# A change to a kernel

A Trainium2 kernel in raw Bass. Each change is traced through the code before it is run; then its result is given, and at the end why.

## The inputs

From the reference program:

~~~python
kernel_name = 'mk_adaln_attn_ffn_d1_seqx_r8_e214e0'
~~~

The reference program's inputs, by name, type and shape:

~~~text
x: float32 [8, 128, 512]
itok_B_0_7: int32 [8]
itok_B_0_23: int32 [8]
L0_cond_W: float32 [512, 512]
L0_cond_Wr: float32 [8, 512]
L0_cond_A: float32 [8, 16, 512]
L0_cond_B: float32 [8, 512, 16]
L0_attn_up_w: float32 [128, 512]
L0_attn_gate_w: float32 [128, 512]
L0_attn_local_point: float32 [128]
L0_attn_local_approx_output: float32 [512, 128]
L0_attn_fuse_weight: float32 [512, 128, 6]
L0_attn_discount_factor: float32 [6]
L0_attn_ffn_gate_w: float32 [1248, 512]
L0_attn_ffn_up_w: float32 [1248, 512]
L0_attn_ffn_down_w: float32 [512, 1248]
L0_cond2_W: float32 [512, 512]
L0_cond2_b: float32 [512]
L0_cond2_lora_As: float32 [32, 512, 16]
L0_cond2_lora_Bs: float32 [32, 16, 512]
L0_ffn_w1: float32 [1376, 512]
L0_ffn_w3: float32 [1376, 512]
L0_ffn_w2: float32 [512, 1376]
L0_ffn_lora_A1: float32 [16, 512]
L0_ffn_lora_B1: float32 [1376, 16]
L0_ffn_lora_A3: float32 [16, 512]
L0_ffn_lora_B3: float32 [1376, 16]
L0_ffn_lora_A2: float32 [16, 1376]
L0_ffn_lora_B2: float32 [512, 16]
~~~

## The kernel

This version passes the check below. Parts that the changes do not touch are left out, as marked.

~~~python
from contextlib import ExitStack
import concourse.bass as bass
from concourse import mybir
ALU = mybir.AluOpType
ACT = mybir.ActivationFunctionType
AX = mybir.AxisListType
F32 = mybir.dt.float32
F32R = mybir.dt.float32r
I32 = mybir.dt.int32
BF16 = mybir.dt.bfloat16
P = 128
BATCH, SEQ, D = 8, 128, 512
# ... lines 13 to 16 left out
KC = D // P
EXPERTS, RANK = 8, 16
# ... lines 19 to 32 left out
P_FFN = P_AP + 1 + ORDERS
PHASES = (((0, 5), (5, 5)), ((0, 6), (6, 5)))
CLASSIC = (0, 2)
RING = 4
WARM = 39
KS = 96
LO_A = slice(64, 96)
LO_B = slice(32, 64)
SU_LOADS = 6
S2_B = 3 * D
KB = TILES * RANK
TOP, BOTTOM = slice(0, KB), slice(KB, 2 * KB)
S_WR = 0
S_LP = S_WR + KC * EXPERTS
S_B2 = S_LP + 1
S_DISC = S_B2 + KC
S_REV = S_DISC + ORDERS
S_IOTA = S_REV + EXPERTS
S_MASK = S_IOTA + EXPERTS
S_ID = S_MASK + TILES
S_COLS = S_ID + P
FIRST = ([("x", 0, 0), ("w", 0, 0)] + [("x", 0, c) for c in range(1, KC)]
         + [("w", 0, 1), ("x", 1, 0), ("x", 1, 1), ("w", 0, 2), ("x", 1, 2), ("x", 1, 3), ("w", 0, 3)])
OUTPUTS = ([(0, c, slice(0, N), KC + c) for c in range(KC)] + [(1, c, slice(0, N), c) for c in range(KC - 1)]
           + [(1, KC - 1, slice(0, N // 2), KC - 1), (1, KC - 1, slice(N // 2, N), KC)])
SLOT = [p % RING for p in range(P_FFN)]
P_CHUNK, P_HALF, P_FULL = ([], []), [], []
for _s in range(2):
    for _ph, (_c0, _n) in enumerate(PHASES[_s]):
        for _i in range(_n):
            P_CHUNK[_s].append(len(SLOT))
# ... lines 64 to 70 stand in the diff
    if _s == 0:
        P_S13 = len(SLOT)
        P_S2 = P_S13 + 1
        P_W2 = P_S2 + 4
        SLOT += [3, 0, 1, 2, 3, 0, 1, 2, 3]
PIECES = len(SLOT)
PLANE = 7 * 256
PART1 = (slice(0, 256), slice(1536, 1792))
PART2 = (slice(256, 1792), slice(0, 1536))
RAW1 = (slice(0, 256), slice(2816, 3072))
RAW2 = (slice(512, 2048), slice(1024, 2560))
RAWS = {"A11": (0, 2816), "A21": (256, 2560), "A12": (512, 2304), "A22": (768, 2048)}
SUMS = {"S1": 1024, "S2": 1280, "S3": 1536, "S4": 1792}
OPERAND = {"A11": (0, 1536), "A12": (256, 1280), "A22": (512, 1024),
           "S1": (768, 0), "S2": (1024, 256), "S3": (1280, 512), "S4": (1536, 768)}
B11, B21, B22, T1, T2, T3, T4 = range(7)
B12 = T4
BANK_A, BANK_B, BANK_C, BANK_E = (2, 4), (3, 5), 1, 0
PASS = ((0, 2, 3, 1), (0, 4, 5, 1))
def x_count(h, c):
    return KC * h + c + 1
def place(s, c):
    for ph, (c0, n) in enumerate(PHASES[s]):
        if c0 <= c < c0 + n:
            return ph, c - c0, n
def build(nc, x, ids_b, slot_ids, small, pieces, lora_a, lora_b, stk_up, out):
    with ExitStack() as ctx:
        def sb(name, shape, dt=F32):
            return ctx.enter_context(nc.sbuf_tensor(name, shape, dt))
        def sem(name):
            return ctx.enter_context(nc.semaphore(name))
# ... lines 102 to 108 stand in the diff
        HF2 = [nc.alloc_sbuf_tensor_at(f"HF2{g}", [P, 2, N], F32, offset=G_AT + g * SLOT_BYTES) for g in (5, 7, 9, 11)]
        X = sb("X", [P, HALVES, KC, N])
        WU = sb("WU", [P, 2, 2, PLANE], F32R)
        DW = sb("DW", [P, 2, 2, N], F32R)
        raw = sb("raw", [P, 6, N])
        T = sb("T", [P, 8, N])
        ga_raw = sb("ga_raw", [P, BATCH * KC * RANK])
        sm = sb("sm", [P, S_COLS])
        idb = sb("idb", [P, BATCH], I32)
        idf = sb("idf", [P, BATCH])
        slot_i = sb("slot_i", [1, BATCH], I32)
        slot_f = sb("slot_f", [1, 3, BATCH])
        slot_ok = sb("slot_ok", [1, BATCH], I32)
        WR = sb("WR", [P, KC, 2, EXPERTS], F32R)
        warm = sb("warm", [P, P], BF16)
        unused = sb("unused", [P, 1])
        coef = sb("coef", [P, ORDERS])
        lang = sb("lang", [P, BATCH, EXPERTS])
        S13 = sb("S13", [KS, D], F32R)
        S2 = sb("S2", [KS, 4 * D], F32R)
        SU = sb("SU", [KS, 4 * P], F32R)
        su_raw = sb("su_raw", [KS, 4 * P])
        lg = sb("lg", [P, BATCH, EXPERTS])
        lg2 = sb("lg2", [P, BATCH, EXPERTS])
        eq = sb("eq", [P, 2, BATCH, EXPERTS])
        one1 = sb("one1", [P, BATCH, EXPERTS])
        one2 = sb("one2", [P, BATCH, EXPERTS])
        col = sb("col", [P, 8, BATCH])
        PS = ctx.enter_context(nc.psum_tensor("PS", [P, 8, N], F32))
        PB = [PS[:, i, :] for i in range(8)]
        raw_flat = raw[:].rearrange("p a n -> p (a n)")
        wu_flat = WU[:].rearrange("p a b n -> p (a b n)")
        def wu_at(k):
            return wu_flat[:, k:k + 2 * N].rearrange("p (b n) -> p b n", b=2)
        XS = [[HT[:, T2 + k // 2, k % 2] for k in range(KC)], [G[:, KC + k] for k in range(KC)]]
        CW = [G[:, k] for k in range(KC)]
        CA, CB, UPW, GATEW = G[:, 8], G[:, 9], DW[:, 0], DW[:, 1]
        GATED = [G[:, 10], G[:, 11]]
        APW = [wu_at(2 * N * m) for m in range(ORDERS + 1)]
        TERM = [[G[:, 2 * m + h] if m < ORDERS else DW[:, h] for m in range(ORDERS + 1)] for h in range(HALVES)]
        H = [[HT[:, (B11, B21)[c // 2], c % 2] for c in range(KC)], [HT[:, (B12, B22)[c // 2], c % 2] for c in range(KC)]]
        XS2 = [[HT[:, T1 + k // 2, k % 2] for k in range(KC)], [HT[:, T3, 0], HT[:, T3, 1], G[:, 10], G[:, 11]]]
        W2 = [G[:, 2 * k] for k in range(KC)]
        A2S = G[:, 8]
        B2S = DW
        MASKED = [wu_at(0), wu_at(2 * N)]
        gb_raw = T[:, 6:8, :]
        LT = T[0:2 * EXPERTS, 6:8, :]
        HFQ = [{B11: HF[:, 0, 0:2], B21: HF[:, 0, 2:4], B12: HF[:, 1, 0:2], B22: HF[:, 1, 2:4]},
               {B11: HF2[0][:], B21: HF2[1][:], B12: HF2[2][:], B22: HF2[3][:]}]
        LOGITS, LOWB, GATEST = (0, 2), (1, 6), (2, 0)
        LOGITST = LOGITS[0]
        BASE1 = ((3, 7, 4, 5), (0, 1, 2, 3))
        UPB, GATEB = (4, 6), (5, 7)
        APB = ((0, 1, 2, 3), (4, 5, 6, 7))
# ... lines 164 to 169 stand in the diff
        ids_in = sem("ids_in")
        slots_in = sem("slots_in")
        raw_in = [sem(f"raw_in{s}") for s in range(RING)]
        lora_a_in, lora_b_in = sem("lora_a_in"), sem("lora_b_in")
        su_in = sem("su_in")
        out_done = sem("out_done")
        warm_ready = sem("warm_ready")
        logits_t_done = sem("logits_t_done")
        logits_done = sem("logits_done")
        low_done = sem("low_done")
        gates_t_done = sem("gates_t_done")
        base_done = sem("base_done")
        upgate_done = sem("upgate_done")
        order_done = sem("order_done")
        approx_done = sem("approx_done")
        p1_done, p2_done, p3_done, p4_done = sem("p1_done"), sem("p2_done"), sem("p3_done"), sem("p4_done")
        p5_done, p6_done, p7_done = sem("p5_done"), sem("p6_done"), sem("p7_done")
        classic_done = sem("classic_done")
        half_read = sem("half_read")
        pass_done = sem("pass_done")
        down1_done, down2_done = sem("down1_done"), sem("down2_done")
        merge_done = sem("merge_done")
        hi_first = sem("hi_first")
        stacked_low = sem("stacked_low")
        hi_w = sem("hi_w")
        hi_x = sem("hi_x")
        hi_wr = sem("hi_wr")
        hi_low = sem("hi_low")
        hi_base = sem("hi_base")
# ... lines 199 to 201 left out
        silu = [sem("silu0"), sem("silu1")]
        copied_ab, copied_bc, copied_e = sem("copied_ab"), sem("copied_bc"), sem("copied_e")
# ... lines 204 to 219 left out
        base_ready = sem("base_ready")
# ... lines 221 to 238 left out
        merged = sem("merged")
# ... lines 240 to 243 left out
        def raw_slot(p):
            k = (0, 1, 4, 5)[SLOT[p]]
            return raw[:, k, :]
        def raw_count(p):
            return 16 * SLOT[:p + 1].count(SLOT[p])
        def before_in_slot(p):
            return max(q for q in range(p) if SLOT[q] == SLOT[p])
# ... lines 251 to 259 left out
        def fast(s, c):
            return c if s == 0 else C1 + c - CLASSIC[1]
        def unit(s, c):
            return C1 * s + c
        def merge_of(c):
            return c if c < 6 else 12 + (c - 6)
        MERGE_HALF, MERGE_FULL = 6, 17
        def par(s, c):
            return place(s, c)[1] % 2
        def wu_set(s, c):
            return (par(s, c) + s) % 2
        def wu_prior(s, c):
            ph, i, _ = place(s, c)
            return c - 2 if i >= 2 or place(s, c - 1)[1] % 2 == 1 else (c - 1 if i == 0 else c - 3)
        def g_pair(s, c, part):
            i = place(s, c)[1]
            return G[:, 2 * i:2 * i + 2, part, :]
        def g_of(s, c, h):
            return G[:, 2 * place(s, c)[1] + h]
        def full_w(s, j):
            return DW[:, j] if j < 2 else wu_at(2 * PLANE * (1 - s) + 2 * N * (j - 2))
        block = ctx.enter_context(nc.Block())
        @block.sync
        def _(sp):
            for kind, h, c in FIRST:
                if kind == "x":
                    sp.dma_start(X[:, h, c, :], x[h, c]).then_inc(x_in[h][c], 16)
                else:
                    sp.dma_start(raw_slot(P_CW + c), pieces[P_CW + c]).then_inc(raw_in[SLOT[P_CW + c]], 16)
            for p in range(RING, PIECES):
                sp.wait_ge(w_ready, before_in_slot(p) + 1)
                sp.dma_start(raw_slot(p), pieces[p]).then_inc(raw_in[SLOT[p]], 16)
            for n, (h, c, cols, _) in enumerate(OUTPUTS):
                sp.wait_ge(out_ready, n + 1)
                sp.dma_start(out[h, c, :, cols], X[:, h, c, cols]).then_inc(out_done, 16)
            sp.wait_ge(out_done, 16 * len(OUTPUTS))
        @block.gpsimd
        def _(pool):
# ... lines 298 to 308 stand in the diff
                for row in (b % TILES * RANK, KB + b % TILES * RANK):
                    pool.dma_start(gb_raw[row:row + RANK, b // TILES, :], lora_b[s]).then_inc(lora_b_in, 16)
            for q in range(1, SU_LOADS):
                pool.wait_ge(su_ready, q)
                pool.dma_start(su_raw[:], stk_up[q]).then_inc(su_in, 16)
        @block.scalar
        def _(act):
            def copy(o, i):
                return nc.scalar.activation(o, i, ACT.Copy)
            def x_hi(h, c):
                act.wait_ge(x_in[h][c], 16)
                copy(XS[h][c][:, 0, :], X[:, h, c, :]).then_inc(hi_x, 1)
            def w_hi(p, dst):
                act.wait_ge(raw_in[SLOT[p]], raw_count(p))
                copy(dst[:, 0, :], raw_slot(p)).then_inc(hi_w, 1)
            def gate_low(h):
                act.wait_ge(low_mul, h + 1)
                copy(GATED[h][:, 0, :], T[:, 2 + h, :]).then_inc(hi_low, 1)
            def base_hi(h, c):
                act.wait_ge(base_done, KC * h + c + 1)
                hi = copy(H[h][c][:, 0, :], PB[BASE1[h][c]][:])
                if h == 0:
                    hi = copy(HF[:, 0, c, :], PB[BASE1[h][c]][:])
                hi.then_inc(hi_base, 1)
            act.wait_ge(warm_ready, 1)
            nc.scalar.activation(unused[:], warm[:, 0:1], ACT.Exp)
            for kind, h, c in FIRST:
                if kind == "x":
                    x_hi(h, c)
# ... lines 338 to 363 left out
            for m in range(ORDERS + 1):
                p = P_AP + m
                act.wait_ge(raw_in[SLOT[p]], raw_count(p))
# ... lines 367 to 390 left out
            def part1_hi(s, c, free, n):
                act.wait_ge(free, n)
                p = P_CHUNK[s][c]
                if s == 0:
                    act.wait_ge(raw_in[SLOT[p]], raw_count(p))
                else:
                    act.wait_ge(merged, merge_of(c) + 1)
                k = par(s, c)
                copy(WU[:, wu_set(s, c), 0, PART1[k]], raw_flat[:, RAW1[k]]).then_inc(hi_w, 1)
            def part2_hi(s, c, free, n):
                act.wait_ge(free, n)
                act.wait_ge(sums_done, fast(s, c) + 1)
                k = par(s, c)
                copy(WU[:, wu_set(s, c), 0, PART2[k]], raw_flat[:, RAW2[k]]).then_inc(hi_w, 1)
            def half_hi(s, q):
# ... lines 406 to 408 left out
                if s == 0:
                    act.wait_ge(raw_in[SLOT[p]], raw_count(p))
                else:
                    act.wait_ge(merged, MERGE_HALF + q + 1)
                copy(DW[:, q % 2, 0, :], raw_slot(p)).then_inc(hi_w, 1)
            def full_hi(s, j):
                if j == 0:
                    act.wait_ge(half_read, (5, 11)[s])
                if j == 2:
                    act.wait_ge(p4_done, fast(s, (8, 9)[s]) + 1)
                p = P_FULL[s] + j
                if s == 0:
                    act.wait_ge(raw_in[SLOT[p]], raw_count(p))
                else:
                    act.wait_ge(merged, MERGE_FULL + j + 1)
                copy(full_w(s, j)[:, 0, :], raw_slot(p)).then_inc(hi_w, 1)
            def copy_ab(s, c, free, n):
                k = par(s, c)
                act.wait_ge(free, n)
                act.wait_ge(p1_done, fast(s, c) + 1)
                copy(PB[BANK_B[k]], PB[BANK_A[k]]).then_inc(copied_ab, 1)
            def copy_bc(s, c, free, n):
                act.wait_ge(free, n)
                act.wait_ge(p6_done, fast(s, c) + 1)
                copy(PB[BANK_C], PB[BANK_B[par(s, c)]]).then_inc(copied_bc, 1)
            def copy_e(s, c):
                if fast(s, c):
                    act.wait_ge(added_d, fast(s, c))
                act.wait_ge(p5_done, fast(s, c) + 1)
                copy(T[:, 4, :], PB[BANK_E]).then_inc(copied_e, 1)
            def silu_of(s, c, h, done, n, bank):
                act.wait_ge(done, n)
                if unit(s, c):
                    act.wait_ge(g_mul[h], unit(s, c))
                nc.scalar.activation(T[:, h, :], PB[bank], ACT.Silu).then_inc(silu[h], 1)
            def fast_silu(s, c, h):
                k = par(s, c)
                silu_of(s, c, h, (p2_done, p3_done)[h], fast(s, c) + 1, (BANK_A, BANK_B)[h][k])
            def g_hi(s, c):
                for h in range(HALVES):
                    act.wait_ge(g_mul[h], unit(s, c) + 1)
                copy(g_pair(s, c, 0), T[:, 2:4, :]).then_inc(hi_g, 1)
            def steady(s, c):
                part1_hi(s, c + 1, p4_done, fast(s, wu_prior(s, c + 1)) + 1)
                copy_bc(s, c, g_mul[0], unit(s, c))
                g_hi(s, c - 1)
                copy_e(s, c)
                part2_hi(s, c + 1, p4_done, fast(s, wu_prior(s, c + 1)) + 1)
                fast_silu(s, c, 0)
                copy_ab(s, c + 1, silu[1], unit(s, c - 1) + 1)
                fast_silu(s, c, 1)
            def su_hi(q):
                act.wait_ge(su_in, 16 * (q + 1))
                if q:
                    act.wait_ge(merge_done, merge_of(2 * q - 1) + 1)
                copy(SU[:], su_raw[:]).then_inc(hi_su, 1)
# ... lines 465 to 517 left out
            act.wait_ge(raw_in[SLOT[P_S13]], raw_count(P_S13))
            copy(S13[:], raw_slot(P_S13)[0:KS]).then_inc(hi_w, 1)
            for k in range(4):
                act.wait_ge(raw_in[SLOT[P_S2 + k]], raw_count(P_S2 + k))
                copy(S2[:, k * D:(k + 1) * D], raw_slot(P_S2 + k)[0:KS]).then_inc(hi_w, 1)
# ... lines 523 to 558 left out
            act.wait_ge(merged, 1)
# ... lines 560 to 567 left out
            act.wait_ge(merged, 2)
# ... lines 569 to 577 left out
            copy_ab(1, 2, g_mul[1], unit(1, 0) + 1)
# ... lines 579 to 584 left out
            copy_bc(1, 2, g_mul[1], unit(1, 1) + 1)
# ... lines 586 to 588 left out
            copy_ab(1, 3, g_mul[0], unit(1, 1) + 1)
# ... lines 590 to 595 left out
            copy_bc(1, 5, g_mul[0], unit(1, 5))
# ... lines 597 to 604 left out
            part1_hi(1, 6, p4_done, fast(1, 4) + 1)
            part2_hi(1, 6, p4_done, fast(1, 4) + 1)
            copy_ab(1, 6, pass_added, 8 + 3)
            su_hi(4)
            part1_hi(1, 7, p4_done, fast(1, 5) + 1)
            copy_bc(1, 6, pass_added, 8 + 8)
            copy_e(1, 6)
            part2_hi(1, 7, p4_done, fast(1, 5) + 1)
# ... lines 613 to 620 left out
            copy_bc(1, 10, g_mul[0], unit(1, 10))
# ... lines 622 to 631 left out
        def _(dve):
# ... lines 633 to 686 left out
            def base_lo(h, c):
                dve.wait_ge(hi_base, KC * h + c + 1)
                lo(H[h][c][:, 1, :], PB[BASE1[h][c]][:], H[h][c][:, 0, :]).then_inc(base_ready, 1)
# ... lines 690 to 774 left out
            def sums(s, c):
                p = P_CHUNK[s][c]
                if s == 0:
                    for k in range(2):
                        dve.wait_ge(raw_in[SLOT[p + k]], raw_count(p + k))
                else:
                    dve.wait_ge(merged, merge_of(c) + 1)
                if fast(s, c):
# ... lines 783 to 788 left out
                V.tensor_tensor(sum_at("S2"), sum_at("S1"), raws(s, c, "A11"), ALU.subtract).then_inc(dve_step, 1)
                dve.wait_ge(dve_step, n + 3)
                V.tensor_tensor(sum_at("S4"), raws(s, c, "A12"), sum_at("S2"), ALU.subtract).then_inc(sums_done, 1)
# ... lines 792 to 802 left out
            def full_lo(s, j):
                w_lo(P_FULL[s] + j, full_w(s, j))
            def add_b(s, c):
                bank = PB[BANK_B[par(s, c)]]
                dve.wait_ge(copied_bc, fast(s, c) + 1)
                dve.wait_ge(copied_e, fast(s, c) + 1)
                V.tensor_tensor(bank, bank, T[:, 4, :], ALU.add).then_inc(added_b, 1)
            def add_d(s, c):
                dve.wait_ge(p7_done, fast(s, c) + 1)
                V.tensor_tensor(T[:, 5, :], PB[BANK_C], T[:, 4, :], ALU.add).then_inc(added_d, 1)
            def mul0(s, c):
                dve.wait_ge(p4_done, fast(s, c) + 1)
                dve.wait_ge(silu[0], unit(s, c) + 1)
                V.tensor_tensor(T[:, 2, :], PB[BANK_C], T[:, 0, :], ALU.mult).then_inc(g_mul[0], 1)
            def mul1(s, c):
                dve.wait_ge(added_d, fast(s, c) + 1)
                dve.wait_ge(silu[1], unit(s, c) + 1)
                V.tensor_tensor(T[:, 3, :], T[:, 5, :], T[:, 1, :], ALU.mult).then_inc(g_mul[1], 1)
            def g_lo(s, c):
                dve.wait_ge(hi_g, unit(s, c) + 1)
                lo(g_pair(s, c, 1), T[:, 2:4, :], g_pair(s, c, 0)).then_inc(g_ready, 1)
            def steady(s, c):
                mul0(s, c - 1)
                if s and c % 2 == 0:
                    su_lo(c // 2 + 1)
                sums(s, c + 1)
                part1_lo(s, c + 1)
                g_lo(s, c - 1)
                add_b(s, c)
                add_d(s, c)
                part2_lo(s, c + 1)
            def pass_add(s, ph):
                for n, bank in enumerate(PASS[ph]):
                    o, h = 2 * ph + n // 2, n % 2
                    dve.wait_ge(pass_done, 8 * s + 4 * ph + n + 1)
                    V.tensor_tensor(X[:, h, o, :], PB[bank], X[:, h, o, :], ALU.add).then_inc(pass_added, 1)
            def su_lo(q):
                dve.wait_ge(hi_su, q + 1)
                V.tensor_tensor(SU[LO_B], su_raw[LO_B], f32(SU[LO_B]), ALU.subtract).then_inc(su_ready, 1)
            def merge_chunk(c):
                p = P_CHUNK[1][c]
                for k in range(2):
                    dve.wait_ge(raw_in[SLOT[p + k]], raw_count(p + k))
                dve.wait_ge(merge_done, merge_of(c) + 1)
                at = 0 if par(1, c) == 0 else 2048
                dst = raw_flat[:, at:at + 2 * N]
                update = PS[:, 6:8, :].rearrange("p b n -> p (b n)")
                V.scalar_tensor_tensor(dst, update, SCALING, dst, ALU.mult, ALU.add).then_inc(merged, 1)
            def merge_piece(p, n, bank):
                dve.wait_ge(raw_in[SLOT[p]], raw_count(p))
                dve.wait_ge(merge_done, n + 1)
                V.scalar_tensor_tensor(raw_slot(p), PB[bank], SCALING, raw_slot(p), ALU.mult, ALU.add).then_inc(merged, 1)
# ... lines 855 to 861 stand in the diff
            steps[0] += 2
            q1 = HFQ[0]
            dve.wait_ge(dve_step, steps[0])
            t_add(q1[B11], q1[B12], q1[B11])
            t_add(T[:, 6:8, :], q1[B22], q1[B12])
            dve.wait_ge(t_made, 1)
            t_add(q1[B22], q1[B22], q1[B11])
            dve.wait_ge(t_made, 3)
            t_add(q1[B21], q1[B21], q1[B22])
            t_lo(T1, q1[B11], 1)
            dve.wait_ge(t_made, 4)
            t_lo(T4, q1[B21], 2)
            t_lo(T2, q1[B22], 3)
            t_lo(T3, T[:, 6:8, :], 4)
            sums(0, 0)
            part1_lo(0, 0)
            part2_lo(0, 0)
            for h in range(HALVES):
                for c in range(KC):
                    dve.wait_ge(approx_done, KC * h + c + 1)
                    V.tensor_tensor(X[:, h, c, :], PB[APB[h][c]][:], X[:, h, c, :], ALU.add).then_inc(res_added, 1)
            sums(0, 1)
            part1_lo(0, 1)
            add_b(0, 0)
            add_d(0, 0)
            part2_lo(0, 1)
            mul1(0, 0)
            for c in range(1, 4):
                steady(0, c)
# ... lines 891 to 893 left out
            g_lo(0, 3)
            add_b(0, 4)
            add_d(0, 4)
# ... lines 897 to 899 left out
            g_lo(0, 4)
# ... lines 901 to 910 left out
            add_b(0, 5)
            add_d(0, 5)
# ... lines 913 to 919 left out
            g_lo(0, 8)
            add_b(0, 9)
            full_lo(0, 1)
            add_d(0, 9)
# ... lines 924 to 926 left out
            g_lo(0, 9)
# ... lines 928 to 931 left out
            for k in range(4):
                dve.wait_ge(hi_w, P_S2 + k + 1)
                rows, cols = LO_A if k < 3 else LO_B, slice(k * D, (k + 1) * D)
                V.tensor_tensor(S2[rows, cols], raw_slot(P_S2 + k)[rows], f32(S2[rows, cols]), ALU.subtract).then_inc(w_ready, 1)
# ... lines 936 to 961 left out
            def base2_lo(h, c):
                dve.wait_ge(hi_base, KC * (HALVES + h) + c + 1)
                lo(H[h][c][:, 1, :], q2[((B11, B21), (B12, B22))[h][c // 2]][:, c % 2, :], H[h][c][:, 0, :]).then_inc(base_ready, 1)
# ... lines 965 to 970 left out
            def classic_mul(c, h):
                dve.wait_ge(classic_done, 4 * c + 2 * h + 2)
                dve.wait_ge(silu[h], unit(1, c) + 1)
# ... lines 974 to 983 left out
            dve.wait_ge(base_ready, 4 * KC)
# ... lines 985 to 1000 left out
            g_lo(1, 0)
# ... lines 1002 to 1007 left out
            classic_mul(1, 1)
            dve.wait_ge(t_made, 8)
            t_lo(T4, q2[B21], 8)
            g_lo(1, 1)
            su_lo(2)
            sums(1, 3)
            part1_lo(1, 3)
            add_b(1, 2)
            add_d(1, 2)
            part2_lo(1, 3)
            merge_chunk(4)
            mul1(1, 2)
            for c in range(3, 5):
                steady(1, c)
                if c == 3:
                    merge_chunk(5)
                else:
                    merge_half(0)
                mul1(1, c)
            mul0(1, 4)
            half_lo(1, 0)
            g_lo(1, 4)
            add_b(1, 5)
            merge_half(1)
            add_d(1, 5)
            half_lo(1, 1)
            mul1(1, 5)
            mul0(1, 5)
            g_lo(1, 5)
            merge_half(2)
# ... lines 1038 to 1045 stand in the diff
            merge_chunk(6)
            sums(1, 6)
            part1_lo(1, 6)
            part2_lo(1, 6)
            merge_chunk(7)
            pass_add(1, 1)
            su_lo(4)
            sums(1, 7)
            part1_lo(1, 7)
            add_b(1, 6)
            add_d(1, 6)
            part2_lo(1, 7)
            merge_chunk(8)
            mul1(1, 6)
            for c in range(7, 10):
                steady(1, c)
                if c < 9:
# ... lines 1063 to 1079 stand in the diff
            g_lo(1, 10)
            merge_full(4)
            full_lo(1, 4)
            for n, (h, c, cols, bank) in enumerate(OUTPUTS):
                dve.wait_ge(down2_done, n + 1)
                V.tensor_tensor(X[:, h, c, cols], PB[bank][:, cols], X[:, h, c, cols], ALU.add).then_inc(out_ready, 1)
        @block.tensor
        def _(pe):
            def product(o, w, xx, cols, start, stop):
                pe.matmul(o, w[:, 1, cols], xx[:, 0, :], start=start, stop=False)
                pe.matmul(o, w[:, 0, cols], xx[:, 1, :], start=False, stop=False)
                return pe.matmul(o, w[:, 0, cols], xx[:, 0, :], start=False, stop=stop)
            def chunk(k):
                return slice(k * P, (k + 1) * P)
            def logits(h, k):
                bank, xk = PB[LOGITS[h]], XS[h][k]
                if k:
                    pe.matmul(bank[0:EXPERTS, :], WR[:, k, 0, :], xk[:, 1, :], start=False, stop=False,
                              skip_group_check=True)
                mm = pe.matmul(bank[0:2 * EXPERTS, :], WR[:, k, :, :].rearrange("p a e -> p (a e)"), xk[:, 0, :],
                               start=(k == 0), stop=(k == KC - 1))
                if k == 0:
                    pe.matmul(bank[0:EXPERTS, :], WR[:, k, 0, :], xk[:, 1, :], start=False, stop=False,
                              skip_group_check=True)
                if k == KC - 1:
                    mm.then_inc(logits_t_done, 1)
            def transpose_logits():
                for h in range(HALVES):
                    pe.wait_ge(logits_copied, HALVES)
                    for t in range(TILES):
                        a = (TILES * h + t) * 2 * EXPERTS
                        mm = pe.transpose(PB[LOGITST][:, a:a + 2 * EXPERTS], LT[:, h, chunk(t)],
                                          sm[0:2 * EXPERTS, S_ID:S_ID + 2 * EXPERTS])
                mm.then_inc(logits_done, 1)
            def low_rank(h, w, bank, ready, count, between=None):
                for k in range(KC):
# ... lines 1116 to 1118 left out
                    mm = product(PB[bank][:], w, XS[h][k], chunk(k), k == 0, k == KC - 1)
                mm.then_inc(low_done, 1)
            def base(xs, banks, ws, p0, frees, between=None):
                for k in range(KC):
# ... lines 1123 to 1125 left out
                    for o in range(KC):
                        if k == 0 and frees[o] is not None:
                            pe.wait_ge(*frees[o])
                        product(PB[banks[o]][:], ws[k], xs[k], chunk(o), k == 0, False)
            def add_low(h, banks, w, low, n):
                pe.wait_ge(low_ready, n)
                for o in range(KC):
                    product(PB[banks[o]][:], w, low, chunk(o), False, True).then_inc(base_done, 1)
            def transpose_gates(h):
                pe.wait_ge(gates_done, h + 1)
                for t in range(TILES):
                    mm = pe.transpose(PB[GATEST[h]][:, chunk(t)], T[:, 4 + h, chunk(t)], sm[:, S_ID:S_ID + P])
# ... lines 1138 to 1141 left out
            def base_0(k, between=None):
                pe.wait_ge(x_ready, x_count(0, k))
                pe.wait_ge(*((w_ready, P_CW + k + 1) if k else (first_ready, 1)))
                for o in range(KC):
# ... lines 1146 to 1149 left out
                    product(PB[BASE1[0][o]], CW[k], XS[0][k], chunk(o), k == 0, False)
# ... lines 1151 to 1170 left out
            base(XS[1], BASE1[1], CW, P_CW, [(gates_copied, 2), (low_mul, 1), (gates_copied, 1), (base_ready, 1)])
            frees = {0: (base_ready, 3), 1: (base_ready, 4), 2: (low_mul, 2), 3: (base_ready, 2)}
            for h in range(HALVES):
                for k in range(2):
                    pe.wait_ge(w_ready, (P_UP, P_GATE)[k] + 1)
                    pe.wait_ge(*frees[2 * h + k])
                    for c in range(KC):
                        pe.wait_ge(base_ready, KC * h + c + 1)
                        mm = product(PB[(UPB, GATEB)[k][h]][:], (UPW, GATEW)[k], H[h][c], chunk(c), c == 0, c == KC - 1)
# ... lines 1180 to 1182 left out
            for m, h in [(0, 0), (1, 0), (0, 1), (1, 1)] + [(m, h) for m in range(2, ORDERS + 1) for h in range(HALVES)]:
                pe.wait_ge(w_ready, P_AP + m + 1)
                pe.wait_ge(term_ready, split_count(h, m))
                for o in range(KC):
                    if m == 0 and h == 0:
                        pe.wait_ge(base_ready, KC + o + 1)
# ... lines 1189 to 1191 left out
                    mm = product(PB[APB[h][o]][:], APW[m], TERM[h][m], chunk(o), m == 0, m == ORDERS)
# ... lines 1193 to 1198 left out
            def fast_product(s, c, weight, moving, bank, start):
                w, at = WU[:, wu_set(s, c)], OPERAND[weight][par(s, c)]
                for kc in range(2):
                    cols, xx = slice(at + kc * P, at + (kc + 1) * P), HT[:, moving, kc]
                    pe.matmul(bank, w[:, 1, cols], xx[:, 0, :], start=start and kc == 0, stop=False, skip_group_check=not start)
                    pe.matmul(bank, w[:, 0, cols], xx[:, 1, :], start=False, stop=False, skip_group_check=not start)
                    mm = pe.matmul(bank, w[:, 0, cols], xx[:, 0, :], start=False, stop=kc == 1, skip_group_check=not start)
# ... lines 1206 to 1210 left out
            def p5(s, c, free, n, t=0):
# ... lines 1212 to 1215 left out
                fast_product(s, c, "S1", T1, PB[BANK_E], True).then_inc(p5_done, 1)
            def p6(s, c, t=0):
                piece_ready(s, c, 1)
                pe.wait_ge(copied_ab, fast(s, c) + 1)
                if t:
                    pe.wait_ge(t_ready, t)
                fast_product(s, c, "S2", T2, PB[BANK_B[par(s, c)]], False).then_inc(p6_done, 1)
            def p2(s, c):
                pe.wait_ge(copied_ab, fast(s, c) + 1)
                fast_product(s, c, "A12", B21, PB[BANK_A[par(s, c)]], False).then_inc(p2_done, 1)
            def p7(s, c, t=0):
                pe.wait_ge(copied_bc, fast(s, c) + 1)
# ... lines 1228 to 1230 left out
            def p3(s, c):
                pe.wait_ge(added_b, fast(s, c) + 1)
                fast_product(s, c, "S4", B22, PB[BANK_B[par(s, c)]], False).then_inc(p3_done, 1)
            def p4(s, c, t=0):
                pe.wait_ge(added_d, fast(s, c) + 1)
# ... lines 1236 to 1238 left out
            def fast_chunk(s, c, after, e_free=None, next_free=None, t=(0, 0, 0, 0)):
                p6(s, c, t[1])
                p5(s, c, *(e_free or (copied_e, fast(s, c))), t=t[0])
                p2(s, c)
                p7(s, c, t[2])
                after()
                if next_free:
                    p1(s, c + 1, *next_free)
                p3(s, c)
                p4(s, c, t[3])
            def nothing():
                pass
            def half_step(s, n, ready=None):
# ... lines 1252 to 1254 left out
                pe.wait_ge(g_ready, unit(s, j) + 1)
                for k, bank in enumerate(PASS[ph]):
# ... lines 1257 to 1259 left out
                    mm = product(PB[bank], DW[:, n // 2 % 2], g_of(s, j, k % 2), slice(a, a + P), j == 0, j == count - 1)
# ... lines 1261 to 1264 left out
                        pe.wait_ge(pass_done, 8 * s + 4 * ph + 4)
                        pe.nop().then_inc(half_read, 1)
                    else:
                        mm.then_inc(half_read, 1)
            def down(s, h, j, done):
                c0, n = PHASES[s][1]
                pe.wait_ge(w_ready, P_FULL[s] + j + 1)
                pe.wait_ge(g_ready, unit(s, c0 + j) + 1)
                for o in range(KC):
                    mm = product(PB[DOWNB[h][o]], full_w(s, j), g_of(s, c0 + j, h), chunk(o), j == 0, j == n - 1)
                    if j == n - 1:
                        mm.then_inc(done, 1)
            def merge_mm(c):
                even = par(1, c) == 0
                pe.wait_ge(su_ready, c // 2 + 1)
                for d in range(KC):
                    bank = PB[6 + (d // 2 if even else 1 - d // 2)].rearrange("p (k a n) -> p a k n", k=2, a=2)[:, d % 2]
                    mm = pe.matmul(bank, S13[:, chunk(d)], SU[:, c % 2 * 2 * P:(c % 2 + 1) * 2 * P], start=True, stop=True)
                mm.then_inc(merge_done, 1)
            def merge_up(c):
                if c:
                    pe.wait_ge(merged, merge_of(c))
                merge_mm(c)
            def merge_half(q):
                pe.wait_ge(merged, MERGE_HALF + q)
                for k in range(2):
                    n = 2 * q + k
                    ph, j = n // 6, n % 6
                    mm = pe.matmul(PB[7][:, k * 256:(k + 1) * 256], S2[:, chunk(j)],
                                   S2[:, S2_B + ph * 256:S2_B + (ph + 1) * 256], start=True, stop=True)
# ... lines 1295 to 1304 stand in the diff
            p2(0, 0)
            p7(0, 0, 4)
            p1(0, 1, res_added, 5)
            p3(0, 0)
            p4(0, 0)
            for c in range(1, 4):
                fast_chunk(0, c, nothing, next_free=(silu[0], unit(0, c - 1) + 1))
            fast_chunk(0, 4, nothing)
            ready = [[(copied_e, 5), (silu[0], 5), (silu[1], 5), (g_mul[0], 5)],
                     [(pass_added, 1), (silu[0], 4), (silu[1], 4), (pass_added, 4)]]
            for n in range(9):
                half_step(0, n, ready[n // 5])
            p1(0, 5, pass_added, 2)
            half_step(0, 9)
            fast_chunk(0, 5, nothing, (pass_added, 5), (pass_added, 6))
            for c in range(6, 9):
                fast_chunk(0, c, nothing, next_free=(silu[0], unit(0, c - 1) + 1))
            fast_chunk(0, 9, nothing)
            for h in range(HALVES):
                for j in range(5):
                    down(0, h, j, down1_done)
            def low_rank2(h):
                bank = PB[LOW2B[h]]
                pe.wait_ge(lora_ready, h + 1)
                for k in range(KC):
                    pe.wait_ge(x1_ready, x_count(h, k))
                    both = A2S[:, h, chunk(k)]
                    if k:
                        pe.matmul(bank[TOP, :], both[:, TOP], XS2[h][k][:, 1, :], start=False, stop=False,
                                  skip_group_check=True)
                    mm = pe.matmul(bank[:], both, XS2[h][k][:, 0, :], start=(k == 0), stop=(k == KC - 1))
                    if k == 0:
                        pe.matmul(bank[TOP, :], both[:, TOP], XS2[h][k][:, 1, :], start=False, stop=False,
                                  skip_group_check=True)
                mm.then_inc(low_done, 1)
            def add_low2(h):
                pe.wait_ge(low_ready, HALVES + h + 1)
                pe.wait_ge(stacked_low, h + 1)
                for o in range(KC):
                    pe.matmul(PB[BASE2[h][o]][:], B2S[:, h, 1, chunk(o)], MASKED[h][:, 1, :], start=False, stop=False)
                    pe.matmul(PB[BASE2[h][o]][:], B2S[:, h, 0, chunk(o)], MASKED[h][:, 0, :], start=False,
                              stop=True).then_inc(base_done, 1)
            pe.wait_ge(x1_done, 1)
            low_rank2(0)
            base(XS2[0], BASE2[0], W2, P_W2, [(x1_done, 2), (x1_done, 3), (x1_done, 4), (x1_done, KC + 1)])
            pe.wait_ge(lora_ready, HALVES + 1)
            add_low2(0)
            pe.wait_ge(x1_done, KC + 2)
            low_rank2(1)
            def merge_first():
                pe.wait_ge(w_ready, P_S13 + 1)
                for k in range(2):
                    pe.wait_ge(base_ready, HALVES * KC + k + 2)
                merge_up(0)
            base(XS2[1], BASE2[1], W2, P_W2, [(x1_done, KC + 3), (x1_done, KC + 4), (low_mul, HALVES + 1), (base_ready, 2 * KC + 1)],
                 merge_first)
            add_low2(1)
            merge_up(1)
            def classic(c, h, k, free, n):
                piece_ready(1, c, 1)
                pe.wait_ge(free, n)
                w = WU[:, wu_set(1, c)]
                for d in range(KC):
                    if c == 0 and k == 0:
                        pe.wait_ge(base_ready, (HALVES + h) * KC + d + 1)
                    a = 2 * (d // 2) + k
                    a = (a if par(1, c) == 0 else 3 - a) * 256 + d % 2 * P
                    mm = product(PB[CLASSB[c][h][k]], w, H[h][d], slice(a, a + P), d == 0, d == KC - 1)
# ... lines 1373 to 1380 stand in the diff
            merge_up(3)
            classic(1, 1, 0, silu[0], unit(1, 0) + 1)
            p1(1, 2, silu[1], unit(1, 0) + 1)
            classic(1, 1, 1, g_mul[0], unit(1, 0) + 1)
            fast_chunk(1, 2, lambda: merge_up(4), (silu[1], unit(1, 1) + 1), (silu[0], unit(1, 1) + 1), (5, 6, 7, 8))
            fast_chunk(1, 3, lambda: merge_up(5), next_free=(silu[0], unit(1, 2) + 1))
            pe.wait_ge(w_ready, P_S2 + 4)
            fast_chunk(1, 4, lambda: merge_half(0), next_free=(silu[0], unit(1, 3) + 1))
            fast_chunk(1, 5, lambda: merge_half(1))
            merge_half(2)
            last = unit(1, 5) + 1
            ready = [[(copied_e, fast(1, 5) + 1), (silu[0], last - 1), (silu[1], last - 1), (g_mul[0], last)],
                     [(pass_added, 8 + 1), (silu[0], last), (silu[1], last), (pass_added, 8 + 4)]]
# ... lines 1394 to 1402 stand in the diff
                half_step(1, n, ready[n // 6])
# ... lines 1404 to 1414 stand in the diff
            for h, o, cols, bank in OUTPUTS[KC:]:
                if bank >= KC:
                    pe.wait_ge(out_ready, 1)
                for j in range(5):
                    mm = product(PB[bank][:, cols], full_w(1, j), g_of(1, 6 + j, h)[:, :, cols], chunk(o), j == 0, j == 4)
                mm.then_inc(down2_done, 1)
def kernel(**inputs):
    import numpy as np
    import concourse.bacc as bacc
    from concourse.bass_utils import run_bass_kernel_spmd
    a = {k: np.asarray(v) for k, v in inputs.items()}
    def by_chunk(w):
        return w.T.reshape(-1, P, w.shape[0]).transpose(1, 0, 2)
    def padded(w, rows):
        return np.concatenate([w, np.zeros((rows - w.shape[0],) + w.shape[1:], w.dtype)])
    def wide(w):
        return np.concatenate([w, np.zeros((w.shape[0], D - w.shape[1]), w.dtype)], axis=1)
    xs = a["x"].reshape(HALVES, N, KC, P).transpose(0, 2, 3, 1)
    pieces = list(by_chunk(a["L0_cond_W"]).transpose(1, 0, 2))
    pieces.append(by_chunk(a["L0_cond_A"].reshape(EXPERTS * RANK, D)).reshape(P, D))
    pieces.append(a["L0_cond_B"].transpose(0, 2, 1).reshape(EXPERTS * RANK, D))
    pieces.append(by_chunk(a["L0_attn_up_w"]).reshape(P, D))
    pieces.append(by_chunk(a["L0_attn_gate_w"]).reshape(P, D))
    pieces.append(a["L0_attn_local_approx_output"].T)
    pieces += list(a["L0_attn_fuse_weight"].transpose(2, 1, 0))
    def ffn(gate, up, down, phases, between):
        chunks = sum(n for _, n in phases)
        g, u = (by_chunk(padded(w, chunks * P)).reshape(P, KC, chunks, P) for w in (gate, up))
        down = padded(down.T, chunks * P).reshape(chunks, P, D)
        got = []
        for ph, (c0, n) in enumerate(phases):
            for i in range(n):
                for k in (slice(0, 2), slice(2, 4)):
                    pair = [w[:, k, c0 + i].reshape(P, D // 2) for w in (g, u)]
                    got.append(np.concatenate(pair if i % 2 == 0 else pair[::-1], axis=1))
            if ph == 0:
                halves = [down[c0 + j][:, s * D // 2:(s + 1) * D // 2] for s in range(2) for j in range(n)]
# ... lines 1452 to 1457 left out
    stacks = [np.concatenate([w] * 3) for w in
              [a13] + [padded(wide(a2[:, k:k + D]), 32) for k in range(0, C2 * P, D)] + [padded(a["L0_ffn_lora_B2"].T, 32)]]
# ... lines 1460 to 1465 left out
    stk_up = np.zeros((SU_LOADS, 2, 2 * RANK, 2, P), np.float32)
    for c in range(C2):
        for k, b in enumerate((b1, b3)):
            stk_up[c // 2, c % 2, k * RANK:(k + 1) * RANK, k if c % 2 == 0 else 1 - k] = b[:, c]
    stk_up = stk_up.transpose(0, 2, 1, 3, 4).reshape(SU_LOADS, 2 * RANK, 4 * P)
# ... lines 1471 to 1478 left out
        np.eye(P, dtype=np.float32),
    ], axis=1)
    arrays = {
# ... lines 1482 to 1488 left out
        "stk_up": np.concatenate([stk_up] * 3, axis=1),
# ... lines 1490 to 1499 left out
    return got.transpose(0, 3, 1, 2).reshape(BATCH, SEQ, D)
~~~

## The check

Each version is built for the chip and then run in the instruction-level simulator with its race detector on. The run must end, and the outputs must be finite and agree with the reference within bounds. A version can fail by a data race, a semaphore race, a deadlock, NaN or inf, wrong values, a read of memory that it has not written, or a refusal by the build. The simulator fills memory that was never written with NaN and refuses most reads of bytes that still belong to an earlier tile.

## Change 1, to the kernel above

~~~diff
--- before.py
+++ after.py
@@ -64,7 +64,7 @@
             SLOT += [0, 1] if _i % 2 == 0 else [3, 2]
         if _ph == 0:
             P_HALF.append(len(SLOT))
-            SLOT += [2, 3, 0, 1, 2] if _s == 0 else [0, 1, 2, 3, 2, 3]
+            SLOT += [2, 3, 2, 3, 2] if _s == 0 else [0, 1, 2, 3, 2, 3]
         else:
             P_FULL.append(len(SLOT))
             SLOT += [2, 3, 0, 1, 2]
@@ -102,7 +102,7 @@
         AT = 16512
         SLOT_BYTES = 2 * N * 4
         HT_AT, G_AT = AT, AT + 14 * SLOT_BYTES
-        sb("arena", [P, (26 * SLOT_BYTES + 64) // 4])
+        sb("arena", [P, 26 * SLOT_BYTES // 4])
         HT = nc.alloc_sbuf_tensor_at("HT", [P, 7, 2, 2, N], F32R, offset=HT_AT)
         G = nc.alloc_sbuf_tensor_at("G", [P, 12, 2, N], F32R, offset=G_AT)
         HF = nc.alloc_sbuf_tensor_at("HF", [P, HALVES, KC, N], F32, offset=HT_AT + T2 * 2 * SLOT_BYTES)
@@ -164,6 +164,7 @@
         CLASSB = (((0, 1), (2, 3)), ((4, 5), (0, 1)))
         DOWNB = ((4, 5, 6, 7), (0, 1, 2, 3))
         LOW2B = (4, 1)
+        MERGEB = (6, 7, 6, 7, 0)
         BASE2 = ((5, 6, 7, 0), (2, 3, 4, 5))
         x_in = [[sem(f"x_in{h}{c}") for c in range(KC)] for h in range(HALVES)]
         small_in = sem("small_in")
@@ -298,11 +299,11 @@
             pool.dma_start(sm[:], small).then_inc(small_in, 16)
             pool.dma_start(idb[:], ids_b).then_inc(ids_in, 16)
             pool.dma_start(slot_i[:], slot_ids).then_inc(slots_in, 16)
-            pool.dma_start(su_raw[:], stk_up[0]).then_inc(su_in, 16)
             pool.wait_ge(slots_ok, 1)
             for b in range(BATCH):
                 s = pool.value_load(slot_ok[0:1, b:b + 1], min_val=0, max_val=SLOTS - 1)
                 pool.dma_start(ga_raw[:, b * KC * RANK:(b + 1) * KC * RANK], lora_a[s]).then_inc(lora_a_in, 16)
+            pool.dma_start(su_raw[:], stk_up[0]).then_inc(su_in, 16)
             pool.wait_ge(t_ready, 4)
             for b in range(BATCH):
                 s = pool.value_load(slot_ok[0:1, b:b + 1], min_val=0, max_val=SLOTS - 1)
@@ -855,7 +856,7 @@
             def merge_half(q):
                 merge_piece(P_HALF[1] + q, MERGE_HALF + q, 7)
             def merge_full(j):
-                merge_piece(P_FULL[1] + j, MERGE_FULL + j, (6, 7, 6, 7, 0)[j])
+                merge_piece(P_FULL[1] + j, MERGE_FULL + j, MERGEB[j])
             for k in range(2):
                 V.tensor_tensor(HF[:, 1, 2 * k:2 * k + 2, :], f32(HT[:, (B12, B22)[k], :, 0, :]),
                                 f32(HT[:, (B12, B22)[k], :, 1, :]), ALU.add).then_inc(dve_step, 1)
@@ -1038,8 +1039,8 @@
             half_lo(1, 2)
             merge_half(3)
             half_lo(1, 3)
+            merge_half(4)
             pass_add(1, 0)
-            merge_half(4)
             half_lo(1, 4)
             merge_half(5)
             half_lo(1, 5)
@@ -1063,17 +1064,17 @@
                     merge_chunk(c + 2)
                 else:
                     merge_full(0)
+                    merge_full(1)
                 mul1(1, c)
             mul0(1, 9)
             full_lo(1, 0)
-            merge_full(1)
+            g_lo(1, 9)
+            add_b(1, 10)
+            merge_full(2)
             full_lo(1, 1)
-            g_lo(1, 9)
-            merge_full(2)
-            add_b(1, 10)
+            add_d(1, 10)
+            merge_full(3)
             full_lo(1, 2)
-            merge_full(3)
-            add_d(1, 10)
             full_lo(1, 3)
             mul1(1, 10)
             mul0(1, 10)
@@ -1295,10 +1296,9 @@
                 mm.then_inc(merge_done, 1)
             def merge_full(j):
                 pe.wait_ge(merged, MERGE_FULL + max(j - 1, 0))
-                bank = (6, 7, 6, 7, 0)[j]
-                if bank == BANK_E:
+                if MERGEB[j] == BANK_E:
                     pe.wait_ge(copied_e, fast(1, 10) + 1)
-                pe.matmul(PB[bank], S2[:, chunk(6 + j)], S2[:, S2_B:S2_B + D], start=True, stop=True).then_inc(merge_done, 1)
+                pe.matmul(PB[MERGEB[j]], S2[:, chunk(6 + j)], S2[:, S2_B:S2_B + D], start=True, stop=True).then_inc(merge_done, 1)
             p1(0, 0, res_added, 3)
             p5(0, 0, res_added, 1, t=1)
             p6(0, 0, 3)
@@ -1373,8 +1373,8 @@
                 mm.then_inc(classic_done, 1)
             classic(0, 0, 0, base_ready, HALVES * KC + 4)
             classic(0, 0, 1, low_mul, HALVES + 2)
+            classic(0, 1, 0, base_ready, 3 * KC + 1)
             merge_up(2)
-            classic(0, 1, 0, base_ready, 3 * KC + 1)
             classic(0, 1, 1, base_ready, 3 * KC + 2)
             classic(1, 0, 0, base_ready, 3 * KC + 3)
             classic(1, 0, 1, base_ready, 3 * KC + 4)
@@ -1394,9 +1394,9 @@
             for n in range(12):
                 if n in (2, 4, 6):
                     merge_half(2 + n // 2)
-                if n == 8:
+                if n == 7:
                     merge_up(6)
-                if n == 10:
+                if n == 9:
                     merge_up(7)
                 if n == 11:
                     p1(1, 6, pass_added, 8 + 2)
@@ -1404,11 +1404,12 @@
             fast_chunk(1, 6, lambda: merge_up(8), (pass_added, 8 + 5), (pass_added, 8 + 6))
             for c in range(7, 9):
                 fast_chunk(1, c, lambda: merge_up(c + 2), next_free=(silu[0], unit(1, c - 1) + 1))
-            fast_chunk(1, 9, lambda: merge_full(0), next_free=(silu[0], unit(1, 8) + 1))
-            def merge_rest():
-                for j in range(1, 5):
-                    merge_full(j)
-            fast_chunk(1, 10, merge_rest)
+            def merge_two(j):
+                merge_full(j)
+                merge_full(j + 1)
+            fast_chunk(1, 9, lambda: merge_two(0), next_free=(silu[0], unit(1, 8) + 1))
+            fast_chunk(1, 10, lambda: merge_two(2))
+            merge_full(4)
             pe.wait_ge(merged, MERGE_FULL + 4)
             for j in range(5):
                 down(1, 0, j, down2_done)
~~~

### Trace

**Step 1. Hunks in order.**
- SLOT: the five halves of s=0 go from ring slots 2,3,0,1,2 to 2,3,2,3,2. This touches `raw`, `raw_in`, `raw_count` and `before_in_slot`.
- Arena: 64 bytes shorter. HT and G stay at absolute offsets.
- `MERGEB` names the tuple (6,7,6,7,0).
- Pool: the first `su_raw` load moves after the `ga_raw` loads (`su_in`).
- DVE: `merge_full` uses `MERGEB`. `merge_half(4)` moves before `pass_add(1, 0)`. The tail merges are reordered (`merged`, `w_ready`, `added_b`, `added_d`).
- PE: `merge_full` uses `MERGEB`. `classic(0,1,0)` moves before `merge_up(2)`. `merge_up(6)` and `merge_up(7)` come at n=7 and n=9. Full merges run two, two, one.

**Step 2. Ring slots.** Phase 0 of s=0 ends with chunk 4 (i=4) in slots 0,1. The halves follow: h0 slot 2, h1 slot 3, h2 slot 2, h3 slot 3, h4 slot 2. Chunk 5 then takes 0,1.

Do the loads still wait for their readers? `sp.wait_ge(w_ready, before_in_slot(p) + 1)`: h2 waits for h0, h3 for h1, h4 for h2, and chunk 5 for chunk 4's two pieces. `raw_count` uses the same list, and at most one load per slot semaphore is in flight, because `w_ready` for the previous occupant implies it landed. The Trainium skill's DMA page asks for exactly one in-flight DMA per semaphore, and this holds.

**Step 3. Byte overlap in raw.** Slots 2,3 are planes 4,5, columns 2048 to 3071. Chunk 4 is even: it reads 0:2048, and its sums sit at 1024 to 2047. No overlap with h0 to h4. Chunk 5 lands in 0:1024, gated by chunk 4's pieces.

**Step 4. Can the SP queue now block?** h2 waits for `half_lo(0,0)`. Piece 2 reuses DW[0], which PE must first have read, and that read needs h0 ready anyway. h3 and h4 are alike. Before, chunk 5's second piece waited for h3's `w_ready`; now h4's load waits only for h2's and chunk 5's own waits are already met. So `sums(0,5)` gets its data under a weaker condition than before. The wait lines of `half_hi` are left out, but DW reuse needs them.

**Step 5. Arena.** N is 512, so SLOT_BYTES is 4096 and the arena is 106496 bytes. G ends at 16512 + 14·4096 + 12·4096 = 123008. The arena is the first `sb` call. If it starts at 16512, it ends at 123008 exactly and X begins after G. If it starts 64 bytes lower, the last 64 bytes of G[:, 11] would fall on X[:, 0, 0, 0:16].

The skill puts 16 KiB of DMA scratch aside, which gives 16384; what lies in the next 128 bytes is not printed. AT equals 16384 + 128, which fits an allocator mark at 16512 after small constants. The start address cannot be proved from the printed lines. This remains the main open risk. Space only shrinks, so the build has no new limit to meet.

**Step 6. su_raw load.** `su_hi(0)` waits `su_in` 16, and `slots_ok` depends on `slot_i` alone in the printed names. Later loads still wait on `su_ready`. A single load at a time, in the same order.

**Step 7. merge_half(4) earlier on DVE.** It waits `merge_done` 6+4+1 = 11. PE issues it before `half_step(1,4)`, on `merged` 10, which `merge_half(3)` gives. The raw piece is in slot 2 behind h2's `w_ready`, already given by `half_lo(1,2)`. `pass_add(1,0)` then waits for n up to 5, and PE gets there: pieces 0 to 2 are ready. Bank 7 is outside PASS (0,2,3,1).

**Step 8. merge_up(6) at n=7.** It waits `merged` 12, given by DVE `merge_half(5)`. That follows `half_lo(1,4)`, which needs DW[0] after n=5; done. `merge_done` 12 comes from PE at n=6. `su_ready` 4 comes from `su_lo(3)` in `steady(1,4)`. No need of n=7.

`merge_up(7)` at n=9 waits `merged` 13, from `merge_chunk(6)`, behind `half_lo(1,5)`. That needs DW[1] after piece 3, n=6,7, which PE has issued. Placed before n=8 it would still be free, so n=9 closes. Banks 6,7 are disjoint from PASS[1] (0,4,5,1).

**Step 9. PE classic and merge_up(2).** `classic(0,1,0)` waits `base_ready` up to 16. A cycle would need DVE to run `merge_chunk(2)` before its last `base2_lo`. DVE has `dve.wait_ge(base_ready, 4 * KC)` at line 984; the place of `merge_chunk(2)` is left out. Chunk 2 needs slots 0,1 released by chunk 0's split, so a late place is natural, though unproved. The merge banks 6,7 do not meet CLASSB banks 2,3.

**Step 10. Full merges, first pair.** PE in `fast_chunk(1,9)`: both wait `merged` 17, that is 11 chunks plus 6 halves. The last reader of banks 6,7 was `merge_chunk(10)`, the 17th. DVE `merge_full(0)` and `(1)` wait `merge_done` 18 and 19; PE issues them after p7(1,9), whose inputs DVE has given in `steady(1,9)`. Pieces are in slots 2,3, whose previous holder is chunk 9, split in `steady(1,8)`.

**Step 11. Second pair.** PE after p7(1,10): full 2 on bank 6 waits `merged` 18, full 3 on bank 7 waits 19. Their readers were full 0 and full 1, so each bank is free. p7(1,10) needs `copied_bc`, which needs `g_mul[0]` from `mul0(1,9)`, first in the DVE tail.

DVE: `full_lo(1,0)`, `g_lo(1,9)`, `add_b(1,10)`, `merge_full(2)`. Could ACT hold `full_hi(1,2)` before `copy_e(1,10)`? That would now close a cycle through `add_b`. The ACT lines 622 to 631 are left out; in `steady` the copy follows `g_hi` directly. p4(1,10) needs `added_d`, reached after `full_lo(1,1)`, whose merge is already done.

**Step 12. Fifth merge.** `merge_full(4)` comes after p4(1,10), waits `merged` 20 and `copied_e` for bank 0. DVE gives 20 by `merge_full(2)`. Then `merged` 21 covers readers of banks 6,7 before `down`. Bank 0 is rewritten for the outputs only after `down(1,0,4)`, whose `w_ready` follows DVE `merge_full(4)`. Banks 4,5 were last read by chunk 9's silus; `mul1(1,9)` precedes `add_d(1,10)`, on which p4 waited.

**Step 13. Weighing.** Every printed wait closes. Open are the arena's start address (a failure if below 16512), the ACT order near `copy_e(1,10)` and the place of `merge_chunk(2)` (a deadlock if unlucky). The riskiest new access is PE's write of bank 7 by `merge_full(3)`, closed by `pe.wait_ge(merged, MERGE_FULL + max(j - 1, 0))` at 19. The forecast is a pass.

Verdict before the run: it passes the check (chance of passing: 77 in 100).

### Result

The version passed the check.

## Why change 1 passed

A near version failed with a data race:

~~~text
PsumBankConflict: PSUM bank conflict (core 0): PE WRITE(PS) and the earlier DVE READ(PS) both use PSUM bank 7, partitions 0-31, and nothing orders them: the earlier instruction is DVE instruction #439 and engine PE is only synchronized with DVE instructions through #438.
[cut]
~~~

From that version to this one:

~~~diff
--- before.py
+++ after.py
@@ -165,5 +165,5 @@
         DOWNB = ((4, 5, 6, 7), (0, 1, 2, 3))
         LOW2B = (4, 1)
-        MERGEB = (6, 7, 6, 7, 6)
+        MERGEB = (6, 7, 6, 7, 0)
         BASE2 = ((5, 6, 7, 0), (2, 3, 4, 5))
         x_in = [[sem(f"x_in{h}{c}") for c in range(KC)] for h in range(HALVES)]
@@ -1297,4 +1297,6 @@
             def merge_full(j):
                 pe.wait_ge(merged, MERGE_FULL + max(j - 1, 0))
+                if MERGEB[j] == BANK_E:
+                    pe.wait_ge(copied_e, fast(1, 10) + 1)
                 pe.matmul(PB[MERGEB[j]], S2[:, chunk(6 + j)], S2[:, S2_B:S2_B + D], start=True, stop=True).then_inc(merge_done, 1)
             p1(0, 0, res_added, 3)
@@ -1409,7 +1411,6 @@
             fast_chunk(1, 10, lambda: merge_two(2))
             merge_full(4)
+            pe.wait_ge(merged, MERGE_FULL + 4)
             for j in range(5):
-                if j == 2:
-                    pe.wait_ge(merged, MERGE_FULL + 5)
                 down(1, 0, j, down2_done)
             for h, o, cols, bank in OUTPUTS[KC:]:
~~~

It could most easily break where PE leaves the merges for `down(1, 0, 0, down2_done)`, which writes `DOWNB[0]` = (4, 5, 6, 7). DVE's last read of bank 6 is `merge_full(2)` (`merged` 20); its last of bank 7 is `merge_full(3)` (`merged` 21). The preceding PE `merge_full(4)` waits only for 17 + 3 = 20. The line that holds is `pe.wait_ge(merged, MERGE_FULL + 4)`, 21. It suffices because `MERGEB` sends the fifth merge to bank 0, and `down` at j=4 waits for `full_lo(1, 4)`, after that merge's read, before the outputs rewrite bank 0.

The near version lacked that wait before j=0 and had only `MERGE_FULL + 5` at j=2, after the first writes. Its message names a PE write and DVE read of bank 7. Likely #439 is `merge_full(3)` and #438 is `add_d(1, 10)`, directly before it and known to PE through p4's `added_d`. Bank 6 was open too, to its fifth merge (22); no run shows that pair.

The deciding rule, two engines on one bank and quadrant must be ordered, stands in the message and in the Trainium skill's PSUM page.

On a chip. No chip run of this version is shown, and a pass in the simulator leaves that open.

The trace in hindsight. The forecast was right. Step 12 decided it: "`merged` 21 covers readers of banks 6,7 before `down`" recounts correctly as 20 for bank 6 and 21 for bank 7, and it also closes bank 0 through `w_ready`. Step 13 names PE's write of bank 7 by `merge_full(3)` as riskiest, a different access from the one on which the near version failed. Steps 4, 5, 9 and 11 rested partly on left-out lines or an unseen start address. The pass settles, for the check, the doubts about the arena's start, the place of `merge_chunk(2)` and the ACT order near `copy_e(1, 10)`.

To carry over. When merges that rotate over PSUM banks are regrouped, count for each bank the semaphore value of its last DVE read. Compare that value with the last PE wait before the next phase writes the bank.
